# A change to a kernel

A Trainium2 kernel in raw Bass. Each change is traced through the code before it is run; then its result is given, and at the end why.

## The inputs

From the reference program:

~~~python
kernel_name = 'mk_adaln_d1_jaxref_r8_e971c3'
~~~

The reference program's inputs, by name, type and shape:

~~~text
L0_attn_x: float32 [1, 2048, 256]
L0_attn_w_qa: float32 [256, 96]
L0_attn_q_a_norm_w: float32 [96]
L0_attn_w_qb: float32 [96, 3072]
L0_attn_w_kva: float32 [256, 128]
L0_attn_kv_a_norm_w: float32 [64]
L0_attn_w_kvb: float32 [64, 4096]
L0_attn_w_o: float32 [2048, 256]
L0_ffn_w_gate: float32 [256, 8]
L0_ffn_wi_0: float32 [8, 256, 128]
L0_ffn_wi_1: float32 [8, 256, 128]
L0_ffn_wo: float32 [8, 128, 256]
L0_c: float32 [1, 256]
L0_wmod: float32 [256, 1536]
~~~

## The kernel

This version passes the check below. Parts that the changes do not touch are left out, as marked.

~~~python
import itertools
import math
from contextlib import ExitStack
import numpy as np
import concourse.bass as bass
import concourse.mybir as mybir
F32 = mybir.dt.float32
F32R = mybir.dt.float32r
BF16 = mybir.dt.bfloat16
F16 = mybir.dt.float16
U32 = mybir.dt.uint32
ACT = mybir.ActivationFunctionType
ALU = mybir.AluOpType
AXX = mybir.AxisListType.X
P = 128
S, D = 2048, 256
H, QL, KVL = 16, 96, 64
DN, DR, DV = 128, 64, 128
E, M = 8, 128
NT = S // P
NP = H // 2
KD = D // P
BT = 4
NB = NT // BT
BW = BT * P
MASK_AT = BW - P
SCALE = 1.0 / math.sqrt(DN + DR)
# ... lines 28 to 32 left out
PAIRS = [(hp, g) for hp in range(NP) for g in ((3, 1, 2, 0) if hp else (0, 1, 2, 3))]
ITEMS = [(hp, g, h) for hp, g in PAIRS for h in range(2)]
NI = len(ITEMS)
UNITS = []
FIRST_UNIT = []
for _k, (_, _g, _) in enumerate(ITEMS):
    FIRST_UNIT.append(len(UNITS))
    UNITS += [(_k, 2 * _n, None) for _n in range(2 * _g)] + [(_k, BT * _g, 0), (_k, BT * _g + 2, 2)]
NU = len(UNITS)
FIRST_UNIT.append(NU)
# ... lines 43 to 49 stand in the diff
    _due = FIRST_UNIT[CHUNKS[_c][0]] - AHEAD
    _most = 3 if _c < FIRST_CHUNK[6] else 2
    CHUNK_ROUND[_c] = _due if _c + _most >= NC else min(_due, CHUNK_ROUND[_c + 1], CHUNK_ROUND[_c + _most] - 1)
SHIFT_ROUND = [FIRST_UNIT[i] - 3 for i in range(NI)]
PREP_ROUND = [0] * len(PAIRS)
for _p in reversed(range(len(PAIRS))):
    PREP_ROUND[_p] = min([CHUNK_ROUND[FIRST_CHUNK[2 * _p]] - PREP_AHEAD] + [r - 4 for r in PREP_ROUND[_p + 1:_p + 2]])
ROUNDS = range(PREP_ROUND[0], NU + 2)
CHUNKS_AT = {r: [] for r in ROUNDS}
for _c, _r in enumerate(CHUNK_ROUND):
    CHUNKS_AT[_r].append(_c)
def chunks_at(r, half):
# ... lines 62 to 80 stand in the diff
def seed_on_vector(u):
    return UNITS[u][2] == 2
OPS = [0, *itertools.accumulate(1 if d is None else 2 for _, _, d in UNITS)]
SEEDS = {e: [0, *itertools.accumulate(seed_on_vector(u) == (e == "v") for u in range(NU))] for e in "av"}
def adaln_block_kernel(nc, x, w_qa, q_norm, w_qb, w_kva, kv_norm, w_kvb, w_o, w_gate, wi_0, wi_1, wo, c, wmod,
                       cos_t, sin_t, cos_k, sin_k, out):
    stack = ExitStack()
    def sb(scope, name, shape, dt=F32):
        return scope.enter_context(nc.sbuf_tensor(name, shape, dt))
    def sem(name):
        return stack.enter_context(nc.semaphore(name))
    with stack:
        pair0, pair1 = (stack.enter_context(nc.psum_tensor(f"pair{n}", [P, 2, BW], F32)) for n in range(2))
        bank = [pair[:, half, :] for pair in (pair0, pair1) for half in range(2)]
        bank += [stack.enter_context(nc.psum_tensor(f"bank{n}", [P, BW], F32)) for n in range(4, 8)]
        lat = sb(stack, "lat", [P, NT, H * (KVL + 1)])
        w_vo = sb(stack, "w_vo", [P, NP, D])
        ident = sb(stack, "ident", [P, P])
        gates = sb(stack, "gates", [P, 2, D])
# ... lines 100 to 105 stand in the diff
        kt_b_hi = sb(attn, "kt_b_hi", [P, S], F32R)
        kt_b_lo = sb(attn, "kt_b_lo", [P, S], F32R)
        ql_hi = sb(attn, "ql_hi", [QL, S], F32R)
        ql_lo = sb(attn, "ql_lo", [QL, S], F32R)
# ... lines 110 to 122 stand in the diff
    with ExitStack() as own:
        flat = lat[:, :, :].rearrange("p t n -> p (t n)")
        ends = np.cumsum([0, H * (DN + DR), H * (DN + DV), H * D, KD * 6 * D, NT * DR, NT * DR]).tolist()
        wqb, wkvb, wov, wm, ck, sk = (flat[:, a:b] for a, b in zip(ends[:-1], ends[1:]))
        wqb = wqb[0:QL].rearrange("p (h n) -> p h n", h=H)
# ... lines 128 to 130 left out
        ck = ck.rearrange("p (t n) -> p t n", t=NT)
        sk = sk.rearrange("p (t n) -> p t n", t=NT)
        xs = sb(own, "xs", [P, NT, D])
# ... lines 134 to 154 stand in the diff
        stats = sb(own, "stats", [P, NT, 6])
        mv = sb(own, "mv", [P, NT, 2])
        rstd = sb(own, "rstd", [P, NT])
        offset = sb(own, "offset", [P, NT])
        ms = sb(own, "ms", [P, BT, 2])
        rms = sb(own, "rms", [P, BT, 2])
        ld_c, ld_mod, ld_qb, ld_qn, ld_kvb, ld_kvn = (sem(n) for n in ("ld_c", "ld_mod", "ld_qb", "ld_qn", "ld_kvb", "ld_kvn"))
# ... lines 162 to 167 stand in the diff
        wqh_ok, wql_ok = sem("wqh_ok"), sem("wql_ok")
        st_ok, mv_ok, var_ok, rstd_ok, off_ok, xn_ok, xt_mm = (
            sem(n) for n in ("st_ok", "mv_ok", "var_ok", "rstd_ok", "off_ok", "xn_ok", "xt_mm"))
# ... lines 171 to 173 left out
        SIDE_BANK = {("mod", 0): 2, ("k", 0): 6, ("k", 1): 7, ("v", 0): 3, ("v", 1): 2, ("q", 0): 6, ("q", 1): 7, ("q", 2): 4, ("q", 3): 5,
                     ("absorb", 0): 4, ("absorb", 1): 5, ("mod", 1): 4, ("gate", 0): 5,
                     ("out", 0): 0, ("out", 1): 1, ("out", 2): 2, ("out", 3): 3}
        SIDE = list(SIDE_BANK)
        SIDE_AT = {w: n for n, w in enumerate(SIDE)}
# ... lines 179 to 182 left out
        def wait_side_seen(eng, n):
            for e in "av":
                if SIDE_SEEN[e][n + 1] > SIDE_SEEN[e][n]:
                    eng.wait_ge(side_seen[e], SIDE_SEEN[e][n + 1])
        def turned_rows(kind, g):
            if kind == "q":
                return wqb_t[:, 4 * g:4 * g + 4, :], side_of((kind, g)).rearrange("p (h n) -> p h n", h=4)[:, :, 0:QL]
            to = wk_t if kind == "k" else wv_t
            return to[:, 8 * g:8 * g + 8, :], side_of((kind, g)).rearrange("p (h n) -> p h n", h=8)
        even, odd = (wqb.rearrange("p (g two) n -> p g two n", two=2)[:, :, :, DN:].rearrange(
# ... lines 193 to 210 stand in the diff
            return low_rank_pair[b % 2][:, :, 0:2 * (QL + KVL + DR)].rearrange("p a (b n) -> p a b n", b=2)[:, :, :, at:at + n]
        def tiles(w):
            return w.rearrange("p (a b) n -> p a b n", b=2)
        def twin(of, e):
            return of.rearrange("p a b (i e) -> p a b i e", e=2)[:, :, :, :, e]
        def sync(sp):
            def tokens(b):
                sp.dma_start(xs[:, b * BT:b * BT + BT, :],
                             k["x"][0, b * BW:b * BW + BW].rearrange("(t p) d -> p t d", p=P)).then_inc(ld_x[b], 16)
            def rotary(b):
                for to, of in ((ck, k["cos_k"]), (sk, k["sin_k"])):
                    sp.dma_start(to[:, b * BT:b * BT + BT, :],
                                 of[b * BW:b * BW + BW].rearrange("(t p) n -> p t n", p=P)).then_inc(ld_rope[b], 16)
            tokens(0)
            for kd in range(KD):
                sp.dma_start(ccol[:, kd:kd + 1], k["c"][0, kd * P:kd * P + P].rearrange("(p a) -> p a", a=1)).then_inc(ld_c, 16)
# ... lines 227 to 229 left out
            for row, col in ((0, 0), (KVL, 0), (0, 1), (KVL, 2)):
                sp.dma_start(norms[row:row + KVL, col:col + 1], norm).then_inc(ld_kvn, 16)
            tokens(2)
            rotary(1)
            tokens(3)
# ... lines 235 to 240 stand in the diff
            wait_side_seen(sp, SIDE_AT["absorb", 1])
            for part, w in enumerate((wq_hi, wq_lo)):
                raw = w[:, :, :].bitcast(F32)
                sp.dma_start(wq_dram[part, 0:NP].rearrange("g p n -> p g n"), raw).then_inc(wq_out, 16)
            sp.wait_ge(wq_out, 32)
        def gpsimd(pool):
            pool.memset(ident[:, :], 0.0).then_inc(consts, 1)
            pool.memset(ident16[:, :], 0.0).then_inc(consts, 1)
            pool.memset(mask16[:, :], 0.0).then_inc(consts, 1)
            pool.memset(neg_half[:, :], -0.5).then_inc(consts, 1)
            pool.memset(values[:, :, 2 * KVL:], 1.0).then_inc(consts, 1)
            pool.wait_ge(consts, 5)
            for m in (ident, ident16):
                pool.affine_select(out=m[:, :], in_=m[:, :], compare_op=ALU.not_equal, fill=1.0, base=0,
                                   pattern=[[-1, P]], channel_multiplier=1).then_inc(consts, 1)
            pool.affine_select(out=mask16[:, MASK_AT:], in_=mask16[:, MASK_AT:], compare_op=ALU.is_ge, fill=MASKED, base=0,
                               pattern=[[-1, P]], channel_multiplier=1).then_inc(consts, 1)
            def deviations(b):
                of = rstd[:, b * BT:b * BT + BT]
                pool.wait_ge(var_ok, b + 1)
                pool.tensor_tensor(out=of, in0=of, in1=neg_half[:, 0:BT], op=ALU.pow).then_inc(rstd_ok, 1)
            def keys(b):
# ... lines 263 to 266 left out
                of = kk[:, b % 2]
                pool.wait_ge(turned_ok, 3 * b + 3)
                pool.tensor_tensor(out=of[:, :, KVL:KVL + DR], in0=of[:, :, KVL:KVL + DR], in1=krot[:, :, :],
                                   op=ALU.add).then_inc(kk_ok, 1)
                pool.wait_ge(lat_ok, b + 1)
                vb = values[:, b * BT:b * BT + BT, :]
                pool.tensor_copy(vb[:, :, KVL:2 * KVL], of[:, :, 0:KVL]).then_inc(vh_ok, 1)
# ... lines 274 to 289 left out
        def scalar(act):
            act.dma_start(wa[:, :, 0:QL], k["w_qa"].rearrange("(k p) n -> p k n", p=P)).then_inc(ld_a, 16)
            act.dma_start(wa[:, :, QL:], k["w_kva"].rearrange("(k p) n -> p k n", p=P)).then_inc(ld_a, 16)
# ... lines 293 to 311 left out
            def squares(b):
# ... lines 313 to 315 left out
                for at, n in ((0, QL), (QL, KVL)):
                    act.activation(tiles(junk[:, :, at:at + n]), part_of(b, at, n), ACT.Square,
                                   scale=1.0 / math.sqrt(n)).then_inc(sq_ok, 1)
            def turned(kind, g):
                act.wait_ge(side_mm, SIDE_AT[kind, g] + 1)
                to, of = turned_rows(kind, g)
# ... lines 322 to 336 stand in the diff
                act.activation(of[:, :, KVL + DR:], of[:, :, 0:KVL], ACT.Copy).then_inc(twin_ok, 1)
            def high(b, n):
                act.wait_ge(kk_mm, 3 * b + n + 1)
# ... lines 340 to 342 left out
                scale = norms[:, n + 1:n + 2] if n < 2 else 1.0
                act.activation(block_of(kt[n][0], n, b), product_of(3 * b + n), ACT.Copy, scale=scale).then_inc(hi_ok, 1)
            normalise(0)
            act.dma_start(wqb, k["w_qb"].rearrange("p (h n) -> p h n", h=H)).then_inc(ld_qb, 16)
            act.dma_start(qnw[:, :], k["q_norm"].rearrange("(p a) -> p a", a=1)).then_inc(ld_qn, 16)
# ... lines 348 to 362 left out
            high(0, 0)
            high(0, 1)
            turned("q", 2)
# ... lines 366 to 372 stand in the diff
            high(1, 0)
            high(1, 1)
# ... lines 375 to 381 stand in the diff
            high(2, 1)
            act.wait_ge(side_mm, SIDE_AT["gate", 0] + 1)
            act.wait_ge(ms_ok, 2 * NB)
            act.activation(gate_raw, side_of(("gate", 0))[:, :], ACT.Copy).then_inc(side_seen["a"], 1)
            act.activation(size[:, :], side_of(("gate", 0))[:, :], ACT.Abs).then_inc(side_seen["a"], 1)
            twins(3)
            high(2, 2)
            high(3, 0)
            high(3, 1)
            high(3, 2)
# ... lines 392 to 397 stand in the diff
            def statistics(b):
                dve.wait_ge(ld_x[b], 16)
                for t in range(b * BT, b * BT + BT):
# ... lines 401 to 406 left out
                dve.tensor_scalar(rstd[:, at], mv[:, at, 1], LN_EPS, None, ALU.add).then_inc(var_ok, 1)
            def offsets(b):
                at = slice(b * BT, b * BT + BT)
                dve.wait_ge(rstd_ok, b + 1)
                dve.scalar_tensor_tensor(out=offset[:, at], in0=mv[:, at, 0], scalar=-1.0, in1=rstd[:, at], op0=ALU.mult,
                                         op1=ALU.mult).then_inc(off_ok, 1)
            def columns(n):
                dve.wait_ge(side_mm, SIDE_AT["mod", n] + 1)
                dve.tensor_tensor(out=picked[:, :, :], in0=side_of(("mod", n)).rearrange("p (j m) -> p j m", m=P),
                                  in1=ident[:, :].unsqueeze(1).to_broadcast([P, 2 * KD, P]),
                                  op=ALU.mult).then_inc(side_seen["v"], 1)
                wait_side_seen(dve, SIDE_AT["mod", n])
                dve.tensor_reduce(out=modc[:, 2 * n:2 * n + 2, :].rearrange("p j k -> p (j k)"), in_=picked[:, :, :], axis=AXX,
                                  op=ALU.add).then_inc(picked_ok, 1)
# ... lines 421 to 430 stand in the diff
                for hd in range(2):
                    to, of = abs_view(wq_lo, g, hd)
                    hi, _ = abs_view(wq_hi, g, hd)
                    dve.scalar_tensor_tensor(out=to, in0=of, scalar=qscale[:, 0:1], in1=hi.bitcast(F32), op0=ALU.mult,
                                             op1=ALU.subtract).then_inc(side_seen["v"], 1)
            def mean_squares(b):
                if b > 0:
                    dve.wait_ge(rms_ok, b)
                for n, (at, w) in enumerate(((0, QL), (QL, KVL))):
                    dve.wait_ge(sq_ok, 2 * b + n + 1)
                    dve.tensor_reduce(out=ms[:, :, n], in_=junk[:, :, at:at + w], axis=AXX, op=ALU.add).then_inc(ms_ok, 1)
                dve.wait_ge(ms_ok, 2 * b + 2)
                dve.tensor_scalar(rms[:, :, :], ms[:, :, :], RMS_EPS, None, ALU.add).then_inc(mse_ok, 1)
            def rotated(b):
# ... lines 445 to 451 left out
                dve.tensor_tensor(out=tiles(kk[:, b % 2, :, KVL:KVL + DR]), in0=raw, in1=tiles(ck[:, at, :]),
                                  op=ALU.mult).then_inc(turned_ok, 1)
                for e in range(2):
                    dve.tensor_tensor(out=twin(tiles(krot[:, :, :]), e), in0=twin(raw, 1 - e), in1=twin(tiles(sk[:, at, :]), e),
                                      op=ALU.mult).then_inc(turned_ok, 1)
            def scaled(b):
# ... lines 458 to 461 left out
                dve.tensor_tensor(out=tiles(kk[:, b % 2, :, 0:KVL]), in0=part_of(b, QL, KVL),
                                  in1=tiles(rms[:, :, 1:2]).to_broadcast([P, 2, 2, KVL]), op=ALU.mult).then_inc(lat_ok, 1)
                if b > 1:
                    dve.wait_ge(kk_mm, 3 * (b - 2) + 3)
                dve.tensor_tensor(out=tiles(qn[:, b % 2]), in0=part_of(b, 0, QL),
                                  in1=tiles(rms[:, :, 0:1]).to_broadcast([P, 2, 2, QL]), op=ALU.mult).then_inc(qn_ok, 1)
            def low(b, n):
                dve.wait_ge(hi_ok, 3 * b + n + 1)
                to, of, hi = block_of(kt[n][1], n, b), product_of(3 * b + n), block_of(kt[n][0], n, b).bitcast(F32)
                if n == 2:
                    dve.tensor_tensor(out=to, in0=of, in1=hi, op=ALU.subtract).then_inc(lo_ok, 1)
                else:
                    dve.scalar_tensor_tensor(out=to, in0=of, scalar=norms[:, n + 1:n + 2], in1=hi, op0=ALU.mult,
# ... lines 475 to 478 left out
            statistics(1)
            offsets(1)
            statistics(2)
# ... lines 482 to 488 stand in the diff
            statistics(3)
            offsets(3)
            mean_squares(1)
# ... lines 492 to 503 left out
            rotary_low(0, 4)
            mean_squares(3)
            low(1, 2)
            rotated(3)
# ... lines 508 to 514 stand in the diff
            low(3, 1)
            output_rows(dve, 0)
            output_rows(dve, 1)
            low(3, 2)
        def output_rows(dve, n):
            dve.wait_ge(gate_ok, 1)
            dve.wait_ge(side_mm, SIDE_AT["out", n] + 1)
            dve.scalar_tensor_tensor(out=w_vo[:, 2 * n:2 * n + 2, :], in0=side_of(("out", n)).rearrange("p (a n) -> p a n", a=2),
                                     scalar=norms[:, 0:1], in1=gates[:, 0:1, :].to_broadcast([P, 2, D]), op0=ALU.mult,
                                     op1=ALU.mult).then_inc(side_seen["v"], 1)
        def output_weights(pe, g):
# ... lines 526 to 529 left out
            last.then_inc(side_mm, 1)
        def tensor(pe):
            def turned(kind, g):
                to = side_of((kind, g))
                step, rows, of = (4, QL, wqb) if kind == "q" else (8, KVL, wkvb)
# ... lines 535 to 538 left out
                last.then_inc(side_mm, 1)
            def absorbed(g):
                wait_side_seen(pe, SIDE_AT["q", 2 * g + 1])
# ... lines 542 to 544 left out
                last.then_inc(side_mm, 1)
            def modulation(kind, g):
# ... lines 547 to 550 left out
                last.then_inc(side_mm, 1)
# ... lines 552 to 557 left out
            def low_rank(b):
# ... lines 559 to 561 left out
                for t in range(BT):
                    to = low_rank_pair[b % 2][:, t // 2, (t % 2) * (QL + KVL + DR):(t % 2 + 1) * (QL + KVL + DR)]
# ... lines 564 to 596 left out
            wait_side_seen(pe, SIDE_AT["k", 0])
            turned("q", 0)
            wait_side_seen(pe, SIDE_AT["k", 1])
            turned("q", 1)
            wait_side_seen(pe, SIDE_AT["v", 1])
            low_rank(1)
            flip(2)
            wait_side_seen(pe, SIDE_AT["q", 1])
# ... lines 605 to 610 left out
            wait_side_seen(pe, SIDE_AT["q", 3])
# ... lines 612 to 620 left out
            wait_side_seen(pe, SIDE_AT["absorb", 0])
            modulation("mod", 1)
            wait_side_seen(pe, SIDE_AT["absorb", 1])
            modulation("gate", 0)
# ... lines 625 to 628 left out
            output_weights(pe, 1)
            flip_queries(3)
# ... lines 631 to 637 stand in the diff
    o_bank, work_bank = bank[4], bank[5:8]
# ... lines 639 to 672 stand in the diff
        consts_ok = sem("consts_ok")
        work_done = sem("work_done")
        work_seen = {e: sem(f"work_seen_{e}") for e in "av"}
        item_max = sem("item_max")
        spread_ok = sem("spread_ok")
        seeded = {e: sem(f"seeded_{e}") for e in "av"}
        s_done = sem("s_done")
        exp_done = sem("exp_done")
        low_ok = sem("low_ok")
# ... lines 682 to 695 stand in the diff
        with nc.Block() as block:
            @block.sync
            def _(sp):
                before["sync"](sp)
                weights_of = PAIRS[0][0]
                weights_in = 0
# ... lines 702 to 717 stand in the diff
                                         of).then_inc(turn_in[p % 2], 16)
                sp.wait_ge(wq_in, 32 * weights_in)
                for n in range(2):
                    sp.wait_ge(turn_in[n], 64 * (len(PAIRS) // 2))
# ... lines 722 to 729 stand in the diff
                        pool.tensor_tensor(out=q_lo[p % Q_SLOTS][:, hd, :], in0=qf[:, hd, :],
                                           in1=q_hi[p % Q_SLOTS][:, hd, :].bitcast(F32), op=ALU.subtract).then_inc(q_lo_ok, 1)
                def low_parts(u):
                    at = u % PT_RING
                    if UNITS[u][2] is None:
                        pool.wait_ge(exp_done, OPS[u + 1])
                        full = pt[at][:, :, :].rearrange("p a n -> p (a n)")
                        pool.tensor_tensor(out=pt_lo[at][:, :, :].rearrange("p a n -> p (a n)"), in0=full, in1=cut(full),
                                           op=ALU.subtract).then_inc(low_ok, 1)
                    else:
                        for half in range(2):
                            pool.wait_ge(exp_done, OPS[u] + 1 + half)
                            full = pt[at][:, half, live(u, half):]
                            pool.tensor_tensor(out=pt_lo[at][:, half, live(u, half):], in0=full, in1=cut(full),
                                               op=ALU.subtract).then_inc(low_ok, 1)
                for r in ROUNDS:
                    if 0 <= r < NU:
                        low_parts(r)
# ... lines 748 to 762 stand in the diff
                        act.wait_ge(q_sum, 2 * p + hd + 1)
                        act.activation(q_hi[p % Q_SLOTS][:, hd, :], qf[:, hd, :], ACT.Copy).then_inc(q_hi_ok, 1)
                def shift_rows(item):
                    n = WORK[("shift", item)]
                    act.wait_ge(work_done, n + 1)
                    if item >= SHIFTS:
                        act.wait_ge(seeded["v"], item - SHIFTS + 1)
                    act.activation(shift_of(item, 1).rearrange("p a n -> p (a n)"), work_of(n)[:, :], ACT.Copy,
                                   bias=math.log(P_SCALE)).then_inc(work_seen["a"], 1)
                def seed(u):
                    item = UNITS[u][0]
                    if u == FIRST_UNIT[item]:
                        wait_seen(act, WORK[("shift", item)])
# ... lines 776 to 779 left out
                    act.activation(s_pair[u % 2][:, :, :], shift_of(item, 1).to_broadcast([P, 2, BW]),
                                   ACT.Copy).then_inc(seeded["a"], 1)
                def exponentials(u):
                    at = u % PT_RING
                    if u >= PT_RING:
                        act.wait_ge(pv_done, u - PT_RING + 1)
                    if UNITS[u][2] is None:
                        act.wait_ge(s_done, 2 * u + 2)
                        act.activation(pt[at][:, :, :], s_pair[u % 2][:, :, :], ACT.Exp).then_inc(exp_done, 1)
# ... lines 789 to 794 left out
                for r in ROUNDS:
                    if r == 0:
                        act.wait_ge(before["wq_out"], 32)
                        act.wait_ge(before["vl_ok"], NB)
                        act.wait_ge(before["gate_ok"], 1)
                        act.wait_ge(before["mod_ok"], 2)
                    if 0 <= r < NU:
                        exponentials(r)
                    if r in SHIFT_AT:
                        shift_rows(SHIFT_AT[r])
# ... lines 805 to 838 stand in the diff
                    w = WORK[("max", c)]
                    dve.wait_ge(work_done, w + 1)
                    of, to = work_of(w)[:, 0:n * P], mx[:, item % MAXIMA, t, part:part + 1]
                    if part == ITEMS[item][1]:
                        dve.tensor_tensor_reduce(out=of, in0=of, in1=mask16[:, BW - n * P:], scale=1.0, scalar=LOWEST, op0=ALU.add,
                                                 op1=ALU.max, accum_out=to).then_inc(work_seen["v"], 1)
                    else:
                        dve.tensor_reduce(out=to, in_=of, axis=AXX, op=ALU.max).then_inc(work_seen["v"], 1)
# ... lines 847 to 852 stand in the diff
                    if item > 1:
                        dve.wait_ge(work_done, WORK[("shift", item - 2)] + 1)
                    dve.tensor_tensor(out=spread[item % 2][:, :, :], in0=ident[:, :].unsqueeze(1).to_broadcast([P, BT, P]),
                                      in1=nmx[:, item % 2, :].unsqueeze(2).to_broadcast([P, BT, P]),
                                      op=ALU.mult).then_inc(spread_ok, 1)
                def seed(u):
                    item = UNITS[u][0]
                    dve.wait_ge(exp_done, OPS[u - 1])
                    wait_seen(dve, WORK[("shift", item)])
# ... lines 862 to 870 left out
                before["vector"](dve)
                for r in ROUNDS:
                    if r == CHUNK_ROUND[0]:
                        for n in (2, 3):
                            before["output_rows"](dve, n)
                        before["wait_side_seen"](dve, before["SIDE_AT"]["out", NP // 2 - 1])
                    for c in CHUNKS_AT[r]:
# ... lines 878 to 886 stand in the diff
                        evacuate(r - 2)
            @block.tensor
            def _(pe):
                def query_products(p, part):
                    hp, g = PAIRS[p]
                    n = WORK[("q", p, part)]
                    if part == 0 and hp != PAIRS[0][0]:
                        loads = sum(a[0] != b[0] for a, b in zip(PAIRS[:p], PAIRS[1:p + 1]))
# ... lines 895 to 897 left out
                    else:
                        before["wait_side_seen"](pe, before["SIDE_AT"]["gate", 0])
                        pe.wait_ge(before["lo_ok"], 3 * NB - 2 + n)
                    if n == 0:
                        pe.wait_ge(before["wqh_ok"], len(before["moves"]))
                        pe.wait_ge(before["wql_ok"], len(before["moves"]))
                        before["wait_side_seen"](pe, before["SIDE_AT"]["absorb", 1])
# ... lines 905 to 911 left out
                    last.then_inc(work_done, 1)
                def maximum(c):
                    item, t, part, n = CHUNKS[c]
# ... lines 915 to 921 left out
                    pe.matmul(work_of(w)[:, 0:cols], q, kt_hi[h][:, part * BW:part * BW + cols], start=True,
                              stop=True).then_inc(work_done, 1)
# ... lines 924 to 930 left out
                def scores(u, half):
# ... lines 932 to 943 left out
                    to = s_pair[u % 2][:, half, at:]
# ... lines 945 to 949 left out
                def weigh(u):
# ... lines 951 to 954 left out
                    for half in range(2):
                        pe.wait_ge(low_ok, OPS[u + 1] - (0 if d is None or half else 1))
                        for t in range(0 if d is None else d + half, BT):
                            to = o_bank[:, t * (KVL + 1):t * (KVL + 1) + KVL + 1]
# ... lines 959 to 967 left out
                def open_scores():
                    before["wait_side_seen"](pe, before["SIDE_AT"]["out", NP // 2 - 1])
                    pe.wait_ge(consts_ok, 1)
# ... lines 971 to 975 left out
                for r in ROUNDS:
# ... lines 977 to 981 left out
                    if r == 2:
                        pe.wait_ge(before["vl_ok"], NB)
                        pe.wait_ge(before["mod_ok"], 2)
# ... lines 985 to 987 left out
                        for c in chunks_at(r, half):
                            maximum(c)
# ... lines 990 to 996 stand in the diff
def cut(a):
    return a.bitcast(BF16).rearrange("p (n e) -> p n e", e=2)[:, :, 1]
def experts(nc, sb, sem, k):
    bank, lat, ident, gates = k["bank"], k["lat"], k["ident"], k["gates"]
    modc, neg_half, turnstile = k["modc"], k["neg_half"], k["turnstile"]
    up_bank = ((bank[0], bank[1]), (bank[6], bank[7]))
    down_bank, front_bank = bank[2:4], bank[4:6]
    with ExitStack() as own:
# ... lines 1005 to 1081 left out
        with nc.Block() as block:
# ... lines 1083 to 1213 left out
            def _(dve):
                def flip_low(f, t, first=False):
                    hi, lo = (w[:, :, :].rearrange("p j n -> p (j n)") for w in lat_slot(t, first))
# ... lines 1217 to 1358 left out
            def _(pe):
                def flip(f, t, first=False):
# ... lines 1361 to 1368 left out
                    to = flip_bank(f, t, first)
# ... lines 1370 to 1390 left out
                def gate(f):
# ... lines 1392 to 1409 left out
                def down(b, e):
                    pe.wait_ge(inh_ok, b * E + (e + 1))
                    pe.wait_ge(inl_ok, b * E + (2 + e + 1))
                    for t in range(BT):
                        if t % 2 == 0:
                            pe.wait_ge(down_read, b * (BT * E) + (BT * e + t + 2))
                        to = down_bank[t // 2][:, (t % 2) * D:(t % 2) * D + D]
# ... lines 1417 to 1487 left out
~~~

## The check

Each version is built for the chip and then run in the instruction-level simulator with its race detector on. The run must end, and the outputs must be finite and agree with the reference within bounds. A version can fail by a data race, a semaphore race, a deadlock, NaN or inf, wrong values, a read of memory that it has not written, or a refusal by the build. The simulator fills memory that was never written with NaN and refuses most reads of bytes that still belong to an earlier tile.

## Change 1, to the kernel above

~~~diff
--- before.py
+++ after.py
@@ -43,7 +43,7 @@
 CHUNKS = [(_k, _t, _c, BT if _c < _g else _t + 1) for _k, (_, _g, _) in enumerate(ITEMS) for _t in range(BT) for _c in range(_g + 1)]
 NC = len(CHUNKS)
 FIRST_CHUNK = [2 * u for u in FIRST_UNIT]
-PT_RING, SHIFTS, Q_SLOTS, MAXIMA = 4, 4, 3, 4
+PT_RING, SHIFTS, Q_SLOTS, MAXIMA = 4, 3, 3, 4
 AHEAD, PREP_AHEAD = 5, 6
 CHUNK_ROUND = [0] * NC
 for _c in reversed(range(NC)):
@@ -62,19 +62,19 @@
     n = (len(CHUNKS_AT[r]) + 1) // 2
     return CHUNKS_AT[r][n:] if half else CHUNKS_AT[r][:n]
 SHIFT_AT = {r: i for i, r in enumerate(SHIFT_ROUND)}
-PREP_AT = {r + n: (p, n) for p, r in enumerate(PREP_ROUND) for n in range(4)}
+PREP_AT = {r + n: (p, n) for p, r in enumerate(PREP_ROUND) for n in range(3)}
 ITEM_MAX_AT = {FIRST_UNIT[i] - AHEAD: i for i in range(NI)}
-assert len(SHIFT_AT) == len(ITEM_MAX_AT) == NI and len(PREP_AT) == 4 * len(PAIRS)
+assert len(SHIFT_AT) == len(ITEM_MAX_AT) == NI and len(PREP_AT) == 3 * len(PAIRS)
 WORK_ORDER = []
 for _r in ROUNDS:
     WORK_ORDER += [("max", c) for c in CHUNKS_AT[_r]]
     WORK_ORDER += [("shift", SHIFT_AT[_r])] if _r in SHIFT_AT else []
-    WORK_ORDER += [("q", *PREP_AT[_r])] if _r in PREP_AT and PREP_AT[_r][1] < 3 else []
+    WORK_ORDER += [("q", *PREP_AT[_r])] if _r in PREP_AT and PREP_AT[_r][1] < 2 else []
 WORK = {w: n for n, w in enumerate(WORK_ORDER)}
 def seen_by(n):
     use = WORK_ORDER[n]
-    return {"max": "v", "shift": "a", "q": "va"}[use[0]] if use[0] != "q" or use[2] < 2 else ""
-SEEN = {e: [0, *itertools.accumulate(e in seen_by(n) for n in range(len(WORK_ORDER)))] for e in "av"}
+    return {"max": {"v": 1}, "shift": {"a": 1}, "q": {"a": 2} if use[-1] else {"v": 2}}[use[0]]
+SEEN = {e: [0, *itertools.accumulate(seen_by(n).get(e, 0) for n in range(len(WORK_ORDER)))] for e in "av"}
 def live(u, half):
     d = UNITS[u][2]
     return 0 if d is None else (d + half) * P
@@ -100,6 +100,7 @@
         modc = sb(stack, "modc", [P, 4, KD])
         neg_half = sb(stack, "neg_half", [P, NT])
         turnstile = sb(stack, "turnstile", [P, 1])
+        sign = sb(stack, "sign", [P, 1])
         attn = ExitStack()
         kt_a_hi = sb(attn, "kt_a_hi", [P, S], F32R)
         kt_a_lo = sb(attn, "kt_a_lo", [P, S], F32R)
@@ -110,13 +111,14 @@
         values = sb(attn, "values", [P, NT, 2 * KVL + 2], F16)
         ident16 = sb(attn, "ident16", [P, P], BF16)
         mask16 = sb(attn, "mask16", [P, BW], BF16)
-        wq_dram = nc.dram_tensor("wq_parts", (2, NP, QL, 3 * P), F32, kind="Internal").ap()
+        wq_dram = nc.dram_tensor("wq_parts", (2, NP, QL, 2 * P), F32, kind="Internal").ap()
+        sin_swapped = nc.dram_tensor("sin_swapped", (DR, S), F32, kind="Internal").ap()
         attend(nc, sb, sem, locals(), prepare(nc, sb, sem, locals()))
         attn.close()
         experts(nc, sb, sem, locals())
 def prepare(nc, sb, sem, k):
     bank, lat, ident, modc, gates, neg_half = k["bank"], k["lat"], k["ident"], k["modc"], k["gates"], k["neg_half"]
-    turnstile = k["turnstile"]
+    turnstile, sign = k["turnstile"], k["sign"]
     w_vo, wq_dram, values, ident16, mask16 = k["w_vo"], k["wq_dram"], k["values"], k["ident16"], k["mask16"]
     kt = [(k["kt_a_hi"], k["kt_a_lo"]), (k["kt_b_hi"], k["kt_b_lo"]), (k["ql_hi"], k["ql_lo"])]
     low_rank_pair = (k["pair0"], k["pair1"])
@@ -134,21 +136,20 @@
         wqb_t = sb(own, "wqb_t", [P, H, QL])
         wk_t = sb(own, "wk_t", [P, H, KVL])
         ht = sb(own, "ht", [P, KD, BW])
-        wa = sb(own, "wa", [P, KD, QL + KVL + DR])
-        crep = sb(own, "crep", [P, KD, P])
-        wq_hi = sb(own, "wq_hi", [QL, NP, 3 * P], F32R)
-        wq_lo = sb(own, "wq_lo", [QL, NP, 3 * P], F32R)
+        wq_hi = sb(own, "wq_hi", [QL, NP, 2 * P], F32R)
+        wq_lo = sb(own, "wq_lo", [QL, NP, 2 * P], F32R)
         junk = sb(own, "junk", [P, BT, QL + KVL])
         gate_raw = gates[:, :, :].rearrange("p a n -> p (a n)")
         size = junk[:, :, :].rearrange("p t n -> p (t n)")[:, 0:2 * D]
         picked = sb(own, "picked", [P, 2 * KD, P])
+        wa = sb(own, "wa", [P, KD, QL + KVL + DR])
+        crep = sb(own, "crep", [P, KD, P])
         wv_t = sb(own, "wv_t", [P, H, KVL])
         kk = sb(own, "kk", [P, 2, BT, 2 * KVL + DR])
         krot = sb(own, "krot", [P, BT, DR])
         qn = sb(own, "qn", [P, 2, BT, QL])
         qnw = sb(own, "qnw", [QL, 1])
         qscale = sb(own, "qscale", [QL, 1])
-        qminus = sb(own, "qminus", [QL, 1])
         norms = sb(own, "norms", [P, 3])
         ccol = sb(own, "ccol", [P, KD])
         csilu = sb(own, "csilu", [P, KD])
@@ -162,6 +163,7 @@
         ld_x = [sem(f"ld_x_{b}") for b in range(NB)]
         ld_rope = [sem(f"ld_rope_{b}") for b in range(NB)]
         ld_o, ld_a, ld_rows, consts, wq_out = sem("ld_o"), sem("ld_a"), sem("ld_rows"), sem("consts"), sem("wq_out")
+        sign_ok, sines_out = sem("sign_ok"), sem("sines_out")
         ones_ok, qscale_ok, silu_c, crep_ok = sem("ones_ok"), sem("qscale_ok"), sem("silu_c"), sem("crep_ok")
         side_mm, side_seen = sem("side_mm"), {e: sem(f"side_seen_{e}") for e in "av"}
         picked_ok, mod_ok, gate_parts, gate_ok = sem("picked_ok"), sem("mod_ok"), sem("gate_parts"), sem("gate_ok")
@@ -193,18 +195,14 @@
             "p g two (i e) -> p g two i e", e=2)[:, :, :, :, e] for e in range(2))
         def pair_cols(w, at, e):
             return w[:, :, at:at + DR].rearrange("p g (i e) -> p g i e", e=2)[:, :, :, e]
-        moves = []
-        for at, hd in ((KVL, 0), (P, 1)):
-            moves += [(at, 0, even[:, :, hd], 0), (at, 1, odd[:, :, hd], 0)]
-        for at, hd in ((2 * P, 1), (2 * P + DR, 0)):
-            moves += [(at, 0, odd[:, :, hd], 1), (at, 1, even[:, :, hd], 0)]
+        moves = [(at, e, (even, odd)[e][:, :, hd]) for at, hd in ((0, 1), (DR, 0)) for e in range(2)]
         def block_of(w, n, b):
             return w[:, b * BW:b * BW + BW]
         def product_of(n):
             to = bank[6 + n % 2]
             return to[0:QL, :] if n % 3 == 2 else to[:, :]
         def abs_view(w, g, hd):
-            at = 0 if hd == 0 else P + DR
+            at = P + hd * KVL
             return w[:, 4 * g:4 * g + 4, at:at + KVL], side_of(("absorb", g))[0:QL, :].rearrange(
                 "p (j two n) -> p j two n", two=2, n=KVL)[:, :, hd, :]
         def part_of(b, at, n):
@@ -235,6 +233,9 @@
             rotary(2)
             rotary(3)
             sp.dma_start(wov, k["w_o"].rearrange("(h p) n -> p h n", p=P)).then_inc(ld_o, 16)
+            to, of = (w.rearrange("(i e) s -> e i s", e=2) for w in (k["sin_swapped"], k["sin_t"]))
+            for e in range(2):
+                sp.dma_start(to[e], of[1 - e]).then_inc(sines_out, 16)
         def store_query_weights(sp):
             sp.wait_ge(wqh_ok, len(moves))
             sp.wait_ge(wql_ok, len(moves))
@@ -322,15 +323,15 @@
                 act.activation(to, of, ACT.Copy).then_inc(side_seen["a"], 1)
             def absorbed_high(g):
                 act.wait_ge(side_mm, SIDE_AT["absorb", g] + 1)
-                act.wait_ge(qscale_ok, 2)
+                act.wait_ge(qscale_ok, 1)
                 for hd in range(2):
                     to, of = abs_view(wq_hi, g, hd)
                     act.activation(to, of, ACT.Copy, scale=qscale[:, 0:1]).then_inc(side_seen["a"], 1)
             def rotary_weights(those):
                 act.wait_ge(ld_qb, 16)
-                act.wait_ge(qscale_ok, 2)
-                for at, e, of, minus in those:
-                    act.activation(pair_cols(wq_hi, at, e), of, ACT.Copy, scale=(qscale, qminus)[minus][:, 0:1]).then_inc(wqh_ok, 1)
+                act.wait_ge(qscale_ok, 1)
+                for at, e, of in those:
+                    act.activation(pair_cols(wq_hi, at, e), of, ACT.Copy, scale=qscale[:, 0:1]).then_inc(wqh_ok, 1)
             def twins(b):
                 act.wait_ge(lat_ok, b + 1)
                 of = kk[:, b % 2]
@@ -366,7 +367,7 @@
             turned("q", 3)
             twins(1)
             normalise(3)
-            rotary_weights(moves[0:4])
+            rotary_weights(moves)
             squares(2)
             high(0, 2)
             modulate(3)
@@ -375,7 +376,6 @@
             absorbed_high(0)
             absorbed_high(1)
             twins(2)
-            rotary_weights(moves[4:8])
             squares(3)
             high(1, 2)
             high(2, 0)
@@ -392,6 +392,13 @@
         def vector(dve):
             dve.memset(norms[KVL:, 1:2], 1.0).then_inc(ones_ok, 1)
             dve.memset(norms[0:KVL, 2:3], 1.0).then_inc(ones_ok, 1)
+            for n, with_sign in enumerate((1.0, -1.0)):
+                dve.memset(picked[:, 0, :].rearrange("p (i e) -> p i e", e=2)[:, :, n], with_sign).then_inc(sign_ok, 1)
+            dve.wait_ge(sign_ok, 2)
+            dve.wait_ge(consts, 8)
+            dve.tensor_tensor(out=picked[:, 1, :], in0=picked[:, 0, :], in1=ident[:, :], op=ALU.mult).then_inc(sign_ok, 1)
+            dve.wait_ge(sign_ok, 3)
+            dve.tensor_reduce(out=sign[:, :], in_=picked[:, 1, :], axis=AXX, op=ALU.add).then_inc(sign_ok, 1)
             dve.wait_ge(silu_c, 1)
             for kd in range(KD):
                 dve.tensor_copy(crep[:, kd, :], csilu[:, kd:kd + 1].to_broadcast([P, P])).then_inc(crep_ok, 1)
@@ -421,10 +428,10 @@
                 dve.wait_ge(picked_ok, n + 1)
                 dve.tensor_scalar(modc[:, 2 * n + 1, :], modc[:, 2 * n + 1, :], 1.0, None, ALU.add).then_inc(mod_ok, 1)
             def rotary_low(first, last):
-                for n, (at, e, of, minus) in list(enumerate(moves))[first:last]:
+                for n, (at, e, of) in list(enumerate(moves))[first:last]:
                     dve.wait_ge(wqh_ok, n + 1)
                     hi = pair_cols(wq_hi, at, e).bitcast(F32)
-                    dve.scalar_tensor_tensor(out=pair_cols(wq_lo, at, e), in0=of, scalar=(qscale, qminus)[minus][:, 0:1], in1=hi,
+                    dve.scalar_tensor_tensor(out=pair_cols(wq_lo, at, e), in0=of, scalar=qscale[:, 0:1], in1=hi,
                                              op0=ALU.mult, op1=ALU.subtract).then_inc(wql_ok, 1)
             def absorbed_low(g):
                 dve.wait_ge(side_seen["a"], SIDE_SEEN["a"][SIDE_AT["absorb", g] + 1])
@@ -482,7 +489,6 @@
             offsets(2)
             dve.wait_ge(ld_qn, 16)
             dve.tensor_scalar(qscale[:, :], qnw[:, :], SCALE, None, ALU.mult).then_inc(qscale_ok, 1)
-            dve.tensor_scalar(qminus[:, :], qnw[:, :], -SCALE, None, ALU.mult).then_inc(qscale_ok, 1)
             mean_squares(0)
             rotated(0)
             scaled(0)
@@ -508,7 +514,6 @@
             low(2, 0)
             low(2, 1)
             scaled(3)
-            rotary_low(4, 8)
             columns(1)
             low(2, 2)
             low(3, 0)
@@ -631,7 +636,7 @@
         return locals()
 def attend(nc, sb, sem, k, before):
     bank, lat, ident, wq_dram, values = k["bank"], k["lat"], k["ident"], k["wq_dram"], k["values"]
-    ident16, mask16 = k["ident16"], k["mask16"]
+    ident16, mask16, sign = k["ident16"], k["mask16"], k["sign"]
     kt_hi, kt_lo = (k["kt_a_hi"], k["kt_b_hi"]), (k["kt_a_lo"], k["kt_b_lo"])
     ql = (k["ql_hi"], k["ql_lo"])
     s_pair = [k["pair0"], k["pair1"]]
@@ -639,34 +644,31 @@
     with ExitStack() as own:
         turn_by = sb(own, "turn_by", [P, 2, 2, BW])
         qf = sb(own, "qf", [P, 2, BW])
-        shift = [sb(own, "shift_01", [P, 2, BW])]
-        q_hi, q_lo = [], []
-        for n in range(2):
-            q_hi.append(sb(own, f"q_hi_{n}", [P, 2, BW], F32R))
-            q_lo.append(sb(own, f"q_lo_{n}", [P, 2, BW], F32R))
+        by_sin = sb(own, "by_sin", [P, BW])
+        by_cos = sb(own, "by_cos", [P, BW])
+        q_hi, q_lo = [sb(own, "q_hi_0", [P, 2, BW], F32R)], [sb(own, "q_lo_0", [P, 2, BW], F32R)]
+        q_hi.append(sb(own, "q_hi_1", [P, 2, BW], F32R))
+        spread = [sb(own, "spread_0", [P, BT, P], F32R)]
+        wq = [sb(own, "wq_pair_hi", [QL, 2 * P], F32R)]
+        q_lo.append(sb(own, "q_lo_1", [P, 2, BW], F32R))
+        pt_lo = [sb(own, "pt_lo_0", [P, 2, BW], F16)]
         ones_r = sb(own, "ones_r", [P, P], F32R)
         nmx = sb(own, "nmx", [P, 2, BT])
-        sb(own, "gap_condition", [P, 56])
-        wq = [sb(own, "wq_pair_hi", [QL, 3 * P], F32R)]
+        sb(own, "gap_hi", [P, 120])
+        wq.append(sb(own, "wq_pair_lo", [QL, 2 * P], F32R))
+        pt_lo.append(sb(own, "pt_lo_1", [P, 2, BW], F16))
+        pt = [sb(own, "pt_0", [P, 2, BW])]
+        shift = sb(own, "shift", [P, SHIFTS, BW])
         q_hi.append(sb(own, "q_hi_2", [P, 2, BW], F32R))
         q_lo.append(sb(own, "q_lo_2", [P, 2, BW], F32R))
-        pt_lo = [sb(own, "pt_lo_0", [P, 2, BW], F16)]
-        sb(own, "gap_hi", [P, P])
-        wq.append(sb(own, "wq_pair_lo", [QL, 3 * P], F32R))
-        pt = [sb(own, f"pt_{n}", [P, 2, BW]) for n in range(2)]
-        pt_lo.append(sb(own, "pt_lo_1", [P, 2, BW], F16))
-        sb(own, "gap_lo", [P, P])
-        shift.append(sb(own, "shift_23", [P, 2, BW]))
-        sb(own, "gap_picked", [P, P])
-        pt += [sb(own, f"pt_{n}", [P, 2, BW]) for n in range(2, PT_RING)]
+        pt += [sb(own, f"pt_{n}", [P, 2, BW]) for n in range(1, PT_RING)]
         pt_lo += [sb(own, f"pt_lo_{n}", [P, 2, BW], F16) for n in range(2, PT_RING)]
-        spread = [sb(own, "spread_1", [P, BT, P], F32R)]
-        spread.insert(0, sb(own, "spread_0", [P, BT, P], F32R))
+        spread.append(sb(own, "spread_1", [P, BT, P], F32R))
         mx = k["gates"][:, 0, 0:MAXIMA * BT * NG].rearrange("p (m t g) -> p m t g", t=BT, g=NG)
         wq_in = sem("wq_in")
         turn_in = [sem(f"turn_in_{n}") for n in range(2)]
         q_sum = sem("q_sum")
-        q_turned = sem("q_turned")
+        q_swapped = sem("q_swapped")
         q_hi_ok = sem("q_hi_ok")
         q_lo_ok = sem("q_lo_ok")
         opened = sem("opened")
@@ -682,14 +684,11 @@
         pv_done = sem("pv_done")
         o_seen = sem("o_seen")
         def wait_seen(eng, n):
-            use = WORK_ORDER[n]
-            if use[0] == "q" and use[2] == 2:
-                eng.wait_ge(q_sum, 2 * use[1] + 2)
             for e in seen_by(n):
                 eng.wait_ge(work_seen[e], SEEN[e][n + 1])
         def shift_of(item, half):
             at = item % SHIFTS
-            return shift[at // 2][:, at % 2:at % 2 + half, :]
+            return shift[:, at:at + half, :]
         def work_of(n):
             return work_bank[n % 3]
         ROT, PLAIN = (slice(DR, P), slice(0, DR)), (slice(0, DR), slice(DR, P))
@@ -702,16 +701,17 @@
                 for p, (hp, g) in enumerate(PAIRS):
                     if p == 0:
                         sp.wait_ge(before["xt_mm"], 2 * KD)
+                        sp.wait_ge(before["sines_out"], 32)
                     if p == 2:
                         before["store_query_weights"](sp)
                     if hp != weights_of:
                         weights_of, weights_in = hp, weights_in + 1
-                        sp.wait_ge(work_done, WORK[("q", p - 1, 2)] + 1)
+                        sp.wait_ge(work_done, WORK[("q", p - 1, 1)] + 1)
                         for part in range(2):
                             sp.dma_start(wq[part][:, :].bitcast(F32), wq_dram[part, hp]).then_inc(wq_in, 16)
                     if p > 1:
                         sp.wait_ge(q_sum, 2 * p - 2)
-                    for n, name in enumerate(("cos_t", "sin_t")):
+                    for n, name in enumerate(("cos_t", "sin_swapped")):
                         of = k[name].rearrange("d (j g p) -> d j g p", j=BT, g=NG)[:, :, g, :]
                         for half in range(2):
                             sp.dma_start(turn_by[half * DR:half * DR + DR, p % 2, n, :].rearrange("d (j p) -> d j p", j=BT),
@@ -722,8 +722,6 @@
             @block.gpsimd
             def _(pool):
                 before["gpsimd"](pool)
-                pool.wait_ge(before["side_mm"], before["SIDE_AT"]["gate", 0] + 1)
-                pool.memset(ones_r[:, :].bitcast(F32), 1.0).then_inc(consts_ok, 1)
                 def query_low(p):
                     for hd in range(2):
                         pool.wait_ge(q_hi_ok, 2 * p + hd + 1)
@@ -748,15 +746,20 @@
                     p, part = PREP_AT.get(r, (0, 3))
                     if part == 2:
                         query_low(p)
+                    if part == 2 and p == 0:
+                        pool.wait_ge(before["wq_out"], 32)
+                        pool.memset(ones_r[:, :].bitcast(F32), 1.0).then_inc(consts_ok, 1)
             @block.scalar
             def _(act):
-                def query_plain(p, part):
-                    n = WORK[("q", p, part)]
-                    if part == 0 and p > 0:
+                def query_plain(p):
+                    n = WORK[("q", p, 1)]
+                    if p > 0:
                         act.wait_ge(q_lo_ok, 2 * p)
                     act.wait_ge(work_done, n + 1)
-                    act.activation(qf[PLAIN[part], part, :], work_of(n)[PLAIN[part], :], ACT.Copy).then_inc(work_seen["a"], 1)
+                    for hd in range(2):
+                        act.activation(qf[PLAIN[hd], hd, :], work_of(n)[PLAIN[hd], :], ACT.Copy).then_inc(work_seen["a"], 1)
                 def query_high(p):
+                    wait_seen(act, WORK[("q", p, 1)])
                     if p >= Q_SLOTS:
                         act.wait_ge(s_done, 2 * FIRST_UNIT[2 * (p - Q_SLOTS) + 2])
                     for hd in range(2):
@@ -805,34 +808,33 @@
                     if 0 <= r + 2 < NU and not seed_on_vector(r + 2):
                         seed(r + 2)
                     p, part = PREP_AT.get(r, (0, 3))
-                    if part < 2:
-                        query_plain(p, part)
+                    if part == 1:
+                        query_plain(p)
                     if part == 2:
                         query_high(p)
             @block.vector
             def _(dve):
-                def query_turn(p, part):
-                    n = WORK[("q", p, part)]
-                    if part == 0:
-                        if p > 0:
-                            dve.wait_ge(q_lo_ok, 2 * p)
-                        dve.wait_ge(turn_in[p % 2], 64 * (p // 2 + 1))
+                def query_turn(p):
+                    n = WORK[("q", p, 0)]
+                    dve.wait_ge(turn_in[p % 2], 64 * (p // 2 + 1))
+                    if p == 0:
+                        dve.wait_ge(before["sign_ok"], 4)
+                    else:
+                        dve.wait_ge(q_sum, 2 * p)
                     dve.wait_ge(work_done, n + 1)
-                    if part < 2:
-                        rot = ROT[part]
-                        dve.tensor_tensor(out=qf[rot, part, :], in0=work_of(n)[rot, :], in1=turn_by[rot, p % 2, 0, :],
-                                          op=ALU.mult).then_inc(work_seen["v"], 1)
-                    else:
-                        dve.tensor_tensor(out=work_of(n)[:, :], in0=work_of(n)[:, :], in1=turn_by[:, p % 2, 1, :],
-                                          op=ALU.mult).then_inc(q_turned, 1)
-                        query_sum(p)
+                    dve.scalar_tensor_tensor(out=by_sin[:, :], in0=work_of(n)[:, :], scalar=sign[:, :], in1=turn_by[:, p % 2, 1, :],
+                                             op0=ALU.mult, op1=ALU.mult).then_inc(work_seen["v"], 1)
+                    dve.tensor_tensor(out=by_cos[:, :], in0=work_of(n)[:, :], in1=turn_by[:, p % 2, 0, :],
+                                      op=ALU.mult).then_inc(work_seen["v"], 1)
+                def query_swap(p):
+                    dve.wait_ge(work_seen["v"], SEEN["v"][WORK[("q", p, 0)] + 1])
+                    dve.stream_shuffle(by_sin[:, :], by_sin[:, :], [i ^ 1 for i in range(32)]).then_inc(q_swapped, 1)
                 def query_sum(p):
-                    for part in range(2):
-                        wait_seen(dve, WORK[("q", p, part)])
-                    dve.wait_ge(q_turned, p + 1)
-                    by_sin = work_of(WORK[("q", p, 2)])
+                    if p > 0:
+                        dve.wait_ge(q_lo_ok, 2 * p)
+                    dve.wait_ge(q_swapped, p + 1)
                     for hd in range(2):
-                        dve.tensor_tensor(out=qf[ROT[hd], hd, :], in0=by_sin[ROT[hd], :], in1=qf[ROT[hd], hd, :],
+                        dve.tensor_tensor(out=qf[ROT[hd], hd, :], in0=by_sin[ROT[hd], :], in1=by_cos[ROT[hd], :],
                                           op=ALU.add).then_inc(q_sum, 1)
                 def maximum(c):
                     item, t, part, n = CHUNKS[c]
@@ -847,6 +849,8 @@
                 def item_shift(item):
                     g = ITEMS[item][1]
                     wait_seen(dve, WORK[("max", FIRST_CHUNK[item + 1] - 1)])
+                    if item == 0:
+                        dve.wait_ge(before["wq_out"], 32)
                     dve.tensor_reduce(out=nmx[:, item % 2, :], in_=mx[:, item % MAXIMA, :, 0:g + 1], axis=AXX, op=ALU.max,
                                       negate=True).then_inc(item_max, 1)
                     dve.wait_ge(item_max, item + 1)
@@ -878,9 +882,13 @@
                         maximum(c)
                     if r in ITEM_MAX_AT:
                         item_shift(ITEM_MAX_AT[r])
-                    p, part = PREP_AT.get(r, (0, 4))
-                    if part < 3:
-                        query_turn(p, part)
+                    p, part = PREP_AT.get(r, (0, 3))
+                    if part == 2:
+                        query_sum(p)
+                    if part == 0:
+                        query_turn(p)
+                    if part == 1:
+                        query_swap(p)
                     if 0 <= r + 2 < NU and seed_on_vector(r + 2):
                         seed(r + 2)
                     if r >= 2 and UNITS[r - 2][2] == 2:
@@ -990,7 +998,7 @@
                     if r in SHIFT_AT:
                         shift_rows(SHIFT_AT[r])
                     p, part = PREP_AT.get(r, (0, 3))
-                    if part < 3:
+                    if part < 2:
                         query_products(p, part)
                     if r >= 2:
                         weigh(r - 2)
~~~

### Trace

1. Hunks in order.
- `SHIFTS` goes from 4 to 3.
- Query prep goes to 3 rounds with 2 products, and `seen_by` becomes counts.
- New SBUF `sign`. `wq_dram` shrinks to 2*P columns, and a DRAM `sin_swapped` is added.
- Prepare: `wa`/`crep` move, `wq_hi`/`wq_lo` narrow, `qminus` goes.
- `sign_ok`, `sines_out` added. `moves` has 4 entries, `abs_view` sits at `P + hd * KVL`, and sync gains two DMAs.
- `qscale_ok` waits drop to 1. `rotary_weights(moves)` runs once and `rotary_low(4, 8)` goes.
- Vector builds `sign` in `picked`.
- Attend: new layout with `by_sin`, `by_cos`; `wait_seen`, `shift_of`, the sync, pool, scalar, vector and tensor query code follow.

2. Schedule. `FIRST_UNIT` is 0, 2, 4, 8, 12, 18, 24, 32, 40. Run backwards, chunks 48 and 49 sit at round 12, chunk 24 at 4, chunk 8 at -3, chunks 1 to 3 at -5 and chunk 0 at -6. `PREP_ROUND` begins -13, -9, -2, 6. Is some early work number sent down a branch meant for another kind? Numbers 0 to 3 are q(0,0), q(0,1), q(1,0), q(1,1), and chunk 0 is number 4. The printed `3 * NB - 2 + n` gives `lo_ok` 10, 11, 12 for n = 0, 1, 2, on banks 5, 6, 7. Bank 6 held product 10, released at 11; bank 7 held product 11, released at 12. No maximum has a number below 3. The guard at lines 895-897 is left out.

3. Counts. q part 0 is read by two vector instructions, each adding 1 to `work_seen["v"]`, so 2. Part 1 is read by two activations, so 2 on "a". Vector runs chunks before queries and scalar runs shifts before queries, as `WORK_ORDER` does. Bank reuse through `SEEN` is therefore exact.

4. Weights. Columns 0..63 take head 1 rotary and 64..127 head 0 rotary, matching `ROT = (64:128, 0:64)`. Absorbed head 0 lands at 128..191, product rows 0..63, which is `PLAIN[0]`; head 1 is rows 64..127. The four moves give `wqh_ok` 4 and `wql_ok` 4 through the retained `rotary_low(0, 4)`, so `store_query_weights` is met. `qscale_ok` now reaches 1, and both waits ask for 1.

5. Rotation values. The old code gave row 2i the value -q[2i+1]·sin[2i], and row 2i+1 the value q[2i]·sin[2i+1]. Now `sign` is +1 on even partitions and -1 on odd. `sin_swapped` row 2i+1 is sin[2i]. Before the shuffle, row 2i+1 holds -q[2i+1]·sin[2i]; `i ^ 1` puts it in row 2i. Row 2i+1 receives q[2i]·sin[2i+1]. Both agree.

6. Who writes `sign` and `sin_swapped` before use? Memsets reach `sign_ok` 2; `consts` 8 is five memsets plus three selects. The multiply makes 3 and the reduce 4. `query_turn(0)` waits for 4. `columns(0)` later overwrites `picked`: the earlier writes were waited at 2 and 3, and the remaining read is covered by Vector's own waits in `statistics(0)`, on increments of its later instructions. The two swap DMAs add 16 each, and sync waits for 32 before the reads. That is the full-count rule of the Trainium skill's "DMA: Bandwidth & Descriptors".

7. By-buffers. Pair 0: `by_sin`, `by_cos` written, `work_seen` waited, the shuffle increments `q_swapped`, and the sum waits for p+1. Pair 1 waits `q_sum` 2 before overwriting. A middle pair 4 waits 8, and the last pair 31 waits 62. Each in-place shuffle is one instruction with its input waited. `query_sum` operands start at partition 64 or 0 together, so the hang named in the Trainium skill's "VectorE: DVE Perf Modes" is absent. The sign scalar is [P, 1] and legal; only one tensor input is in PSUM.

8. `qf`. Plain rows wait `q_lo_ok` 2p on scalar and rotary rows wait the same on vector. `query_high` waits its own copies and `q_sum`; pool follows `q_hi_ok`. Could the moved wait cycle? `query_low(p-1)` is at least four rounds earlier, so no. Turn slots are reloaded after `q_sum` 2p-2, which follows both reads.

9. Overlays in words from `own`. Prepare: xs 0, wqb_t 4096, wk_t 5632, ht 6656, wq_hi 7680, wq_lo 9728, junk 11776, picked 12416, wa 12928, crep 13376, wv_t 13632, kk 14656, krot 16192, qn 16448. Attend: turn_by 0, qf 2048, by_sin 3072, by_cos 3584, q_hi_0 4096, q_lo_0 5120, q_hi_1 6144, spread_0 7168, wq_pair_hi 7680, q_lo_1 7936, pt_lo_0 8960, ones_r 9472, nmx 9600, gap 9608, wq_pair_lo 9728, pt_lo_1 9984, pt_0 10496, shift 11520, q_hi_2 13056, q_lo_2 14080, pt_1 15104. The weight pairs coincide with hp 0 of `wq_hi` and `wq_lo`, as hp 0 queries need.

10. Is anything over `wq_hi`/`wq_lo` written before the store DMA finishes? `ones_r`, and later `q_lo_1` and `pt_lo`, follow pool's `wq_out` 32. `nmx` follows the new vector wait for item 0. Shift slot 0 covers the tail of `wq_lo` and is written at round -3, before scalar's own wait at round 0. However, `shift_rows(0)` waits for the shift product, which consumes spread, which vector wrote after `wq_out`. That chain orders it. `pt_0` is after round 0.

11. Other overlays. `size` in `junk` under shift: `output_rows` waits `gate_ok`, then the same vector chain leads to scalar. q_hi_2 over `wv_t` is written at round 0 after PE's q(2,1). q_lo_2 over `kk` follows `q_hi_ok` of a scalar that had waited `vl_ok`. The `qf`, `by_sin` and `by_cos` regions over xs follow `work_done`, after PE's flips. The gate code that reads `size` is left out.

12. Three shift slots: item 3 at round 5 waits `seeded["v"]` 1, and item 0's vector seed is unit 1 at round -1. Item 6 waits 4, also past. Scalar's own seeds come earlier. No cycle.

13. Pool waits `wq_out` at round -11. The store is reached after two ungated turn loads and depends only on prepare work, so it does not need pool's later rounds. Sync reloads weights after q part 1, now the last product. Attend's space falls from 19776 to 19712 words; `sign` adds one small tile.

14. Nothing found fails. The riskiest access is shift slot 0 over `wq_lo` at round -3, closed by `dve.wait_ge(before["wq_out"], 32)` in `item_shift` through spread and the shift product. The unseen product guard and the builder's view of the in-place shuffle leave some doubt. The forecast is a pass.

Verdict before the run: it passes the check (chance of passing: 84 in 100).

### Result

The version passed the check. It also gave the right result on a Trainium2 chip.

## Why change 1 passed

A near version failed with a data race:

~~~text
RaceCondition: Single-core race (core 0)
WRITE(ones_r) without proper synchronization with prior op READ(wq_hi) that updates wq_out to 16, but this WRITE only waited on wq_out >= 0. The prior op is SDMA packets on HWDGE queue of SP (qSPDynamicHW) engines 0,1,2,3,4,5,6,7,8,9,10,11,12,13,14,15 (#27 on engine 0).
Prior Instruction I-84 :  SP DMACopy wait:S[side_seen_v]>=5 out=[dt.float32@wq_parts_set:[[256, 96], [24576, 8], [1, 256]]] in=[dt.float32@wq_hi_set:[[2048, 96], [256, 8], [1, 256]]] queue=qSPDynamicHW mode=Copy oob_is_err=True cce_op=AluOpType.bypass single_packet=False ant_dge_precooked=True  update:S[wq_out]+=16
[cut]
~~~

From that version to this one (the hunks that bear on the fault; 5 others are left out):

~~~diff
--- before.py
+++ after.py
@@ -718,6 +723,4 @@
             def _(pool):
                 before["gpsimd"](pool)
-                pool.wait_ge(before["side_mm"], before["SIDE_AT"]["gate", 0] + 1)
-                pool.memset(ones_r[:, :].bitcast(F32), 1.0).then_inc(consts_ok, 1)
                 def query_low(p):
                     for hd in range(2):
@@ -744,4 +747,7 @@
                     if part == 2:
                         query_low(p)
+                    if part == 2 and p == 0:
+                        pool.wait_ge(before["wq_out"], 32)
+                        pool.memset(ones_r[:, :].bitcast(F32), 1.0).then_inc(consts_ok, 1)
             @block.scalar
             def _(act):
@@ -844,4 +850,6 @@
                     g = ITEMS[item][1]
                     wait_seen(dve, WORK[("max", FIRST_CHUNK[item + 1] - 1)])
+                    if item == 0:
+                        dve.wait_ge(before["wq_out"], 32)
                     dve.tensor_reduce(out=nmx[:, item % 2, :], in_=mx[:, item % MAXIMA, :, 0:g + 1], axis=AXX, op=ALU.max,
                                       negate=True).then_inc(item_max, 1)
~~~

Attend's tiles lie over prepare's freed bytes. In 4-byte words per partition, `wq_hi` fills 7680 to 9728 and `wq_lo` 9728 to 11776. `ones_r` is 9472 to 9600 and `nmx` 9600 to 9608, both inside `wq_hi`. The SP DMA in `store_query_weights` still reads `wq_hi`, so their first writers must wait for its completion.

The near version's message names WRITE(ones_r) against READ(wq_hi) by SP DMACopy I-84, with `wq_out` waited only to 0. There Pool waited for the "gate" `side_mm` before its memset, and that says nothing about the DMA. This version moves the memset to p 0, part 2, round -11, behind `pool.wait_ge(before["wq_out"], 32)`. Two DMAs add 16 each, so 32 means both have landed, as "DMA: Bandwidth & Descriptors" requires. The same Pool wait precedes `q_lo_1` at round -7 and every `pt_lo` write.

`nmx` is written by Vector, so `item_shift` has its own wait for item 0. Whether its absence alone would race was not run. No cycle arises: SP issues the store before its first `q_sum` wait, and the store's waits are met by prepare work. The deciding rule, that a compute write to a reused byte needs proof that the DMA reading it is complete, such as a wait for its full count, comes from the message and the skill page.

The trace in hindsight. The forecast was right. Step 10 decided it, on step 9's layout: it closed `ones_r`, `q_lo_1`, `pt_lo` and `nmx` with the two new `wq_out` waits; the near version lacks both, and its message shows the fault for `ones_r` alone. The offsets, rounds, work numbers and space totals recount correctly.

Step 13 is false in "two ungated turn loads": the p 0 load follows `sp.wait_ge(before["xt_mm"], 2 * KD)`, a value of 4, and `sp.wait_ge(before["sines_out"], 32)`. Its conclusion stands, since PE's prepare work meets the first wait and the two DMAs that SP issued earlier meet the second.

Step 2's product guard, step 10's link from spread to the shift product, and step 11's reader of `size` rested on left-out lines. The pass settles the build's view of the in-place shuffle, and the chip run gave right values with it.

To carry over. When a re-layout puts new tiles over a buffer that a DMA still reads, compute the offsets and require, for the first compute write to each overlapping tile, proof of the DMA's completion, such as a wait for its full completion count, directly or through a chain.
